# A change to a kernel

A Trainium2 kernel in raw Bass. Each change is traced through the code before it is run; then its result is given, and at the end why.

## The inputs

From the reference program:

~~~python
kernel_name = 'mk_xattn_ffn_d2_seqx_r4_fa2ed1'
~~~

The reference program's inputs, by name, type and shape:

~~~text
x: float32 [4, 1024, 256]
ctx_768: float32 [4, 77, 192]
mask_BxS2_bk0: bool [4, 77]
mask_BxS2_bf1: bool [4, 77]
L0_xattn_ln_x_g: float32 [192]
L0_xattn_ln_x_b: float32 [192]
L0_xattn_ln_l_g: float32 [256]
L0_xattn_ln_l_b: float32 [256]
L0_xattn_qn_g: float32 [64]
L0_xattn_kn_g: float32 [64]
L0_xattn_Wq: float32 [256, 256]
L0_xattn_Wkv: float32 [512, 192]
L0_xattn_Wlkv: float32 [512, 256]
L0_xattn_Wo: float32 [256, 256]
L0_xattn_bo: float32 [256]
L0_ffn_router_w: float32 [8, 256]
L0_ffn_w1: float32 [8, 1024, 256]
L0_ffn_b1: float32 [8, 1024]
L0_ffn_w2: float32 [8, 256, 1024]
L0_ffn_b2: float32 [8, 256]
L1_xattn_Wq: float32 [256, 256]
L1_xattn_Wk: float32 [192, 256]
L1_xattn_Wv: float32 [192, 256]
L1_xattn_Wo: float32 [256, 256]
L1_ffn_gate_w: float32 [256, 8]
L1_ffn_w1: float32 [8, 256, 512]
L1_ffn_w2: float32 [8, 256, 512]
L1_ffn_w3: float32 [8, 512, 256]
~~~

## The kernel

This version passes the check below. Parts that the changes do not touch are left out, as marked.

~~~python
from contextlib import ExitStack
import concourse.bass as bass
from concourse import mybir
F32 = mybir.dt.float32
F16 = mybir.dt.float16
I32 = mybir.dt.int32
U32 = mybir.dt.uint32
U8 = mybir.dt.uint8
ALU = mybir.AluOpType
ACT = mybir.ActivationFunctionType
AX = mybir.AxisListType
P = 128
B = 4
S = 1024
T = B * S // P
TB = S // P
D = 256
# ... lines 18 to 23 left out
H0, HD0 = 4, 64
# ... lines 25 to 29 left out
WS = 64.0
# ... lines 31 to 35 left out
    def sb(self, name, shape, dt=F32):
        return self.stack.enter_context(self.nc.sbuf_tensor(name, shape, dt))
    def ps(self, name, shape, dt=F32):
        return self.stack.enter_context(self.nc.psum_tensor(name, shape, dt))
    def sem(self, name):
        handle = self.nc.alloc_semaphore(name=name)
        self.own.append(handle)
        return handle
# ... lines 44 to 49 left out
def setup(nc, mem, g):
# ... lines 51 to 58 left out
    g.gain = mem.sb("gain", [P, HD0])
# ... lines 60 to 73 left out
def attention0_inputs(nc, g, a):
    with ExitStack() as st:
# ... lines 76 to 79 left out
        mv = m.sb("mv_c", [M, B, 2])
        ve = m.sb("ve_c", [M, B])
        rstd = m.sb("rstd_c", [M, B])
# ... lines 83 to 88 stand in the diff
        rn = m.sb("rn_c", [M, B * H0])
        kn = m.sb("kn_c", [M, B * H0, HD0])
        khl = m.sb("khl_c", [M, 2, B * H0, HD0], F16)
        mask = m.sb("mask_c", [M, B], U8)
        gq = m.sb("gq_row", [P, HD0])
        gk = m.sb("gk_row", [P, HD0])
# ... lines 95 to 106 left out
        v_step, p_step = m.sem("c_v_step"), m.sem("c_p_step")
        t_done, ev, kv_done, sq_done = m.sem("c_t_done"), m.sem("c_ev"), m.sem("c_kv"), m.sem("c_sq")
        x_step, ld_next = m.sem("c_x"), m.sem("ld_next")
# ... lines 110 to 115 stand in the diff
        def _(sp):
            sp.dma_start(ctx[:], a["ctx"].rearrange("b m d -> m b d")).then_inc(ld_ctx, 16)
            sp.wait_ge(ld_w, 32)
# ... lines 119 to 126 stand in the diff
            sp.wait_ge(ld_next, 16 * 5)
            for arrived in g.x_in:
                sp.wait_ge(arrived, 16)
        @block.scalar
        def _(act):
# ... lines 132 to 145 left out
            act.copy(g.ctxT[:, 0, :, 0:M], tr[:, 0, 0:B * M].rearrange("p (b m) -> p b m", b=B)).then_inc(ev, 1)
            act.copy(g.ctxT[0:DC - P, 1, :, 0:M],
# ... lines 148 to 150 left out
            act.activation(lnT[:, 0], tr[:, 2, 0:B * M].rearrange("p (b m) -> p b m", b=B), ACT.Identity,
                           bias=bx[:, 0:1], scale=gx[:, 0:1]).then_inc(ev, 1)
            act.activation(lnT[0:DC - P, 1], tr[0:DC - P, 3, 0:B * M].rearrange("p (b m) -> p b m", b=B),
                           ACT.Identity, bias=bx[0:DC - P, 1:2], scale=gx[0:DC - P, 1:2]).then_inc(ev, 1)
# ... lines 155 to 160 stand in the diff
                own_v = tr[0:M, b // 2, b % 2 * D:b % 2 * D + D].rearrange("p (h o d) -> p h o d", o=2, d=HD1)
                for o in range(2):
                    act.copy(g.v1[:, b, o:H1:2, o * HD1:(o + 1) * HD1], own_v[:, :, o, :]).then_inc(v1_ev, 1)
            act.wait_ge(v_step, 16)
            act.copy(khl[:, 0], kn[:]).then_inc(hi_done, 1)
            act.wait_ge(kt_done, 1)
            t16 = tr[:].bitcast(F16)
            for n in range(2):
                act.copy(g.kctx[:, n, :, 0:M],
# ... lines 170 to 172 left out
        def _(pool):
# ... lines 174 to 192 left out
            pool.tensor_tensor(rn[:], ss[:], g.neghalf[0:M, 0:B * H0], ALU.pow).then_inc(p_step, 1)
# ... lines 194 to 197 left out
        def _(dve):
# ... lines 199 to 209 left out
            dve.tensor_scalar(ve[:], mv[:, :, 1], LN_EPS, None, ALU.add).then_inc(v_step, 1)
            dve.wait_ge(p_step, 3)
            for b in range(B):
                dve.tensor_scalar(zc[:, b, :], ctx[:, b, :], mv[:, b, 0:1], rstd[:, b:b + 1],
                                  ALU.subtract, ALU.mult).then_inc(v_step, 1)
# ... lines 215 to 217 left out
            dve.tensor_reduce(odd[:], own[:].rearrange("p (r o) -> p o r", o=2), AX.X, ALU.add).then_inc(k1_step, 1)
            dve.wait_ge(k1_step, 2)
            dve.tensor_scalar(g.bias1[:], mask1[:], 1.0, -MASKED, ALU.subtract, ALU.mult).then_inc(k1_step, 1)
            for b in range(B - 1):
                token_rows(b)
            dve.wait_ge(sq_done, 1)
            dve.tensor_reduce(ss[:], sq[:].rearrange("p b (h d) -> p (b h) d", d=HD0), AX.X,
                              ALU.add).then_inc(v_step, 1)
            dve.wait_ge(v_step, 14)
            dve.tensor_scalar(ss[:], ss[:], 1.0 / HD0, RMS_EPS ** 2, ALU.mult, ALU.max).then_inc(v_step, 1)
# ... lines 228 to 233 stand in the diff
                              kv[:, :, 0:D].rearrange("p b (h d) -> p b h d", d=HD0),
                              rn[:].rearrange("p (b h o) -> p b h o", b=B, o=1).to_broadcast([M, B, H0, HD0]),
# ... lines 236 to 241 left out
            dve.tensor_scalar(g.shift[:, B:B + 1], gabs[:], -float(HD0), None, ALU.mult).then_inc(v_step, 1)
            dve.tensor_scalar(g.shift[0:M, 0:B], mask[:], 1.0, -MASKED, ALU.subtract, ALU.mult).then_inc(v_step, 1)
            dve.wait_ge(v_step, 20)
            dve.tensor_scalar(g.shift[0:M, 0:B], g.shift[0:M, 0:B], g.shift[0:M, B:B + 1], None,
                              ALU.add).then_inc(v_step, 1)
            dve.wait_ge(hi_done, 1)
            dve.tensor_tensor(khl[:, 1], kn[:], khl[:, 0], ALU.subtract).then_inc(v_step, 1)
# ... lines 249 to 253 left out
            for b in range(B):
                for hg in range(2):
                    dve.tensor_tensor(g.k1[:, b, hg], kT1[:, hg, b:b + 1, :].to_broadcast([P, 2, M]),
                                      odd[:].rearrange("p (o n) -> p o n", n=1).to_broadcast([P, 2, M]),
# ... lines 258 to 263 stand in the diff
                for _ in range(n):
                    pe.matmul(kv[:, 0, :], g.ident16[:, 0:M], g.blank[:].bitcast(F16).rearrange("p c d -> p (c d)")[:, 0:2 * D],
# ... lines 266 to 283 left out
            for b in range(B):
                pe.matmul(kv[:, b, :], lnT[:, 0, b, :], wkv[:, 0, :], start=True, stop=False)
                last = pe.matmul(kv[:, b, :], lnT[0:DC - P, 1, b, :], wkv[0:DC - P, 1, :], start=False, stop=True)
# ... lines 287 to 307 left out
def summarise(dve, g, run, t0, t1, twice):
# ... lines 309 to 311 left out
    dve.tensor_tensor(tmp[:, 0, :], stats[:, :, 1], stats[:, :, 4], ALU.add).then_inc(steps, 1)
    dve.tensor_tensor(tmp[:, 1, :], stats[:, :, 1], stats[:, :, 4], ALU.subtract).then_inc(steps, 1)
    dve.tensor_tensor(tmp[:, 2, :], stats[:, :, 2], stats[:, :, 5], ALU.add).then_inc(steps, 1)
# ... lines 315 to 318 left out
    dve.scalar_tensor_tensor(tmp[:, 0, :], tmp[:, 3, :], D / 4, tmp[:, 2, :], ALU.mult, ALU.add).then_inc(steps, 1)
    dve.wait_ge(steps, seen + 6)
    grow, eps = (1.0 + LN_EPS, LN_EPS ** 2) if twice else (1.0, LN_EPS)
    dve.tensor_scalar(ve, tmp[:, 0, :], grow / D, eps, ALU.mult, ALU.add).then_inc(steps, 1)
# ... lines 323 to 325 left out
def attention0(nc, g, a):
    HALF = S // 2
    KT = TB + 1
    UNITS = 4
    STEPS = UNITS * KT
# ... lines 331 to 335 left out
    pieces_at = {(b, j): 2 + len(BESIDE) * b + i for b in range(B - 1) for i, j in enumerate(BESIDE)}
    pieces_at.update({(B - 1, j): TB * B - 3 + i for i, j in enumerate((5, 9, 13))})
    ROWS_AFTER = 4
    with ExitStack() as st:
# ... lines 340 to 345 stand in the diff
        rn = m.sb("rn0", [P, 2, 2 * H0])
        qk = m.sb("qk0", [P, 2, 2 * H0, HD0])
        hl = m.sb("hl0", [P, 2, 2, 2 * H0, HD0], F16)
        turned = m.sb("turned", [P, 2, 2, 2, 2, KEYS], F16)
        v = m.sb("v0", [P, 2, KT, D])
        pr = m.sb("probs", [P, 4, 2, HALF])
# ... lines 352 to 357 stand in the diff
        split = m.sb("w_split0", [P, 2, 2, PIECE], F16)
        lo = m.ps("lower_banks", [P, 4, 512])
# ... lines 360 to 363 left out
        t3 = [hi[:].bitcast(F16)[:, i, :].rearrange("p (h t) -> p h t", t=P) for i in range(2)]
        zT_turn = hi[:, 0, 0:2 * P].rearrange("p (k t) -> p k t", k=2)
        pden = hi[:, 1, :]
        py = hi[:, 1, :].rearrange("p (c d) -> p c d", c=2)
# ... lines 368 to 370 left out
        def qk_bank(t):
            return lo[:, 1 + t % 3, :] if t < TB else mid[:, 1, :]
        def v_bank(t):
            return mid[:, t % 2, 0:D] if t < TB else hi[:, 1, 0:D]
        def parts_bank(t):
            return t3[t % 2] if t < TB else t3[0]
        def y_bank(x):
            return spare_py if x == UNITS * B - 1 else py
        def queries(b, part, pair):
            return turned[:, b % 2, 0, part, pair, :]
        def keys(b, part, pair):
            return turned[:, b % 2, 1, part, pair, :]
        z_done, t1_done, e1_done, mm_done = m.sem("l_z"), m.sem("l_t1"), m.sem("l_e1"), m.sem("l_mm")
        sq_done, v_ev, ss_done, rn_done, qk_done = m.sem("l_sq"), m.sem("l_v"), m.sem("l_ss"), m.sem("l_rn"), m.sem("l_qk")
        hi_done, lo_done, t3_done, e3_done = m.sem("l_hi"), m.sem("l_lo"), m.sem("l_t3"), m.sem("l_e3")
        n_done, bo_done, vc_done = m.sem("l_n"), m.sem("l_bo"), m.sem("l_vc")
# ... lines 387 to 392 stand in the diff
        second_kept = m.sem("a_second")
        recycle(nc, g, m)
# ... lines 395 to 398 left out
        def pipeline(stages):
            for s in range(-1, TB + LAG):
                for stage, lag, start in stages:
                    if start <= s - lag < TB:
                        stage(s - lag)
        def turned_at(b, j):
            return b < B - 1 and j % 2 == 0 and j // 2 < TB
        def projected_at(b, j):
            return b < B - 1 and j % 2 == 1 and 0 < j < 2 * TB
        def parted_at(b, j):
            return b < B - 1 and j % 2 == 1 and 0 <= (j - 3) // 2 < TB
        DEN_AT = {0: -1, 6: 0, 10: 1, 16: 2}
        OUT_AT = {2: -2, 4: -1, 12: 0, 14: 1}
        def den_of(b, j):
            u = UNITS * b + DEN_AT[j] if j in DEN_AT else -1
            return u if u >= 0 else None
        def out_of(b, j):
            x = UNITS * b + OUT_AT[j] if j in OUT_AT else -1
            return x if x >= 0 else None
        def units_before(b, j):
            return UNITS * b - 1 + sum(at < j for at in DEN_AT)
# ... lines 420 to 422 left out
        def _(sp):
# ... lines 424 to 441 left out
            def x_rows(b):
                sp.wait_ge(x_done, UNITS * (b + 1))
# ... lines 444 to 464 left out
        def _(pe):
            def turn_z(t):
                pe.wait_ge(z_done, t + 1)
                if 1 <= t < TB:
                    pe.wait_ge(e1_done, t)
                if t >= TB:
                    pe.wait_ge(e3_done, t if t % TB == 0 else t - 1)
                for k in range(2):
# ... lines 473 to 479 stand in the diff
                if 2 <= t < TB:
                    pe.wait_ge(v_ev, t - 1)
                if t >= TB:
# ... lines 483 to 492 stand in the diff
                pe.wait_ge(lo_done, t + 1)
                if 2 <= t < TB:
                    pe.wait_ge(e3_done, t - 1)
                if t >= TB:
                    pe.wait_ge(e1_done, t + 1 if t % TB == TB - 1 else t + 2)
                for what in range(2):
                    for part in range(2):
                        for pair in range(2):
                            h = what * H0 + 2 * pair
                            last = pe.transpose(parts_bank(t)[:, 4 * what + 2 * part + pair, :],
                                                hl[:, t % 2, part, h:h + 2, :].rearrange("p o d -> p (o d)"), g.ident16[:])
                last.then_inc(t3_done, 1)
            def scores(n):
                b, s = divmod(n, STEPS)
                u, k = divmod(s, KT)
                half, pair = divmod(u, 2)
                if n >= 2:
                    pe.wait_ge(e_done, n - 1)
                else:
                    pe.wait_ge(e1_done, TB)
                    pe.wait_ge(qk_done, TB - 1 + n)
# ... lines 514 to 517 left out
                for product, (kp, qp) in enumerate(((0, 0), (0, 1), (1, 0))):
                    for j in range(2):
                        dims = slice(j * HD0, (j + 1) * HD0)
                        last = pe.matmul(sc[0:rows(k), n % 2, j, :], keys(b, kp, pair)[dims, k * P:k * P + rows(k)],
                                         queries(b, qp, pair)[dims, half * HALF:(half + 1) * HALF],
                                         start=(product == 0), stop=(product == 2))
                last.then_inc(s_done, 1)
            def values(n):
                b, s = divmod(n, STEPS)
                u, k = divmod(s, KT)
                pair = u % 2
                pe.wait_ge(e_done, n + 1)
                if n == 0:
                    pe.wait_ge(v_ev, TB)
                if k == 0 and n > 0:
                    pe.wait_ge(ou_done, UNITS * b + u)
                for j in range(2):
                    h = 2 * pair + j
                    last = pe.matmul(po[j * HD0:(j + 1) * HD0, :], v[0:rows(k), b % 2, k, h * HD0:(h + 1) * HD0],
                                     pr[0:rows(k), n % 4, j, :], start=(k == 0), stop=(k == KT - 1))
                last.then_inc(pv_done, 1)
            def denominators(u, tile, added):
                pe.wait_ge(acc_done, TB * (u + 1))
                pe.wait_ge(v_ev, tile)
                if u > 0:
                    pe.wait_ge(r_done, u)
                if added > 0:
                    pe.wait_ge(x_done, added)
                for j in range(2):
                    last = pe.matmul(pden[j * HD0:(j + 1) * HD0, :], g.ones[:, 0:HD0], acc[:, u % 2, j, :],
# ... lines 548 to 554 stand in the diff
                    pe.wait_ge(x_done, x)
# ... lines 556 to 563 stand in the diff
                if turned_at(b, j):
                    turn_z(tile)
                if den_of(b, j) is not None:
                    denominators(den_of(b, j), tile, outputs_before(b, j))
                if out_of(b, j) is not None:
                    output(out_of(b, j), tile, units_before(b, j))
                if projected_at(b, j):
                    if units_before(b, j) > 0:
                        pe.wait_ge(r_done, units_before(b, j))
# ... lines 573 to 580 stand in the diff
            project(1)
            pipeline([(turn_z, 0, 2), (project, 1, 2), (turn_parts, 4, 0),
                      (lambda l: l >= TB - 2 and scores(l - TB + 2), 3, 0)])
            for b in range(B):
                for j in range(SLOTS):
                    n = STEPS * b + 2 * j
                    if n:
                        scores(n + 1)
                    if n + 2 < STEPS * B:
                        scores(n + 2)
# ... lines 591 to 596 stand in the diff
            pe.wait_ge(x_done, UNITS * B)
        @block.scalar
        def _(act):
# ... lines 600 to 616 stand in the diff
                    act.wait_ge(t3_done, t - 1)
                act.copy(hl[:, t % 2, 0], qk[:, t % 2]).then_inc(hi_done, 1)
            def parts_out(t):
                act.wait_ge(t3_done, t + 1)
                at = t % TB * P
                act.copy(turned[:, t // TB % 2, :, :, :, at:at + P].rearrange("p w f n t -> p (w f n) t"), parts_bank(t)
                         ).then_inc(e3_done, 1)
            def weight_high(q):
                act.wait_ge(w_ld[q % 2], 16 * (q // 2) + 16)
                act.wait_ge(w_kept[q % 2], 16 * (q // 2) + 16)
                act.mul(split[:, q % 2, 0, :], raw[:, q % 2, :], WS).then_inc(w_hi, 1)
# ... lines 628 to 640 left out
            def product_out(u):
                act.wait_ge(pv_done, KT * (u + 1))
                if u >= 2:
                    act.wait_ge(o_done, u - 1)
                act.copy(raw_o[:, u % 2, :], po).then_inc(ou_done, 1)
            def inverse(u):
                act.wait_ge(den_done, u + 1)
                if u >= 2:
                    act.wait_ge(o_done, u - 1)
# ... lines 650 to 655 stand in the diff
            squares(1)
            pipeline([(high, 3, 0), (gain_and_shift, 0, 2), (squares, 1, 2), (parts_out, 4, 0),
                      (lambda l: l in pieces_head and weight_high(pieces_head[l]), 1, 0),
                      (lambda l: l >= TB - 2 and exponentials(l - TB + 2), 4, 0)])
            for b in range(B):
                for j in range(SLOTS):
                    n = STEPS * b + 2 * j
# ... lines 663 to 670 stand in the diff
                        product_out(UNITS * b + (2 * j + 1) // KT - 1)
                    if turned_at(b, j):
                        gain_and_shift(tile)
                    if den_of(b, j) is not None:
                        inverse(den_of(b, j))
                    if projected_at(b, j):
# ... lines 677 to 687 stand in the diff
                pool.wait_ge(ss_done, 2 * t + 2)
                pool.tensor_tensor(rn[:, i, :], ss[:, i, :], g.neghalf[:, 0:2 * H0], ALU.pow).then_inc(rn_done, 1)
                pool.wait_ge(z_done, t + 1)
                pool.tensor_tensor(g.x[:, t, :], g.x[:, t, :], bo[:], ALU.add).then_inc(bo_done, 1)
            for b in range(B):
                pool.wait_ge(mm_done, b * TB + 1)
# ... lines 694 to 700 left out
        def _(dve):
            def center(t):
                if t >= 2:
                    dve.wait_ge(t1_done, t - 1)
                dve.tensor_scalar(z[:, t % 2, :], g.x[:, t, :], g.mean[:, t:t + 1], g.rstd[:, t:t + 1],
                                  ALU.subtract, ALU.mult).then_inc(z_done, 1)
            def sums(t):
                i = t % 2
                dve.wait_ge(sq_done, t + 1)
                dve.tensor_reduce(ss[:, i, :], sq[:, i, :].rearrange("p (h d) -> p h d", d=HD0), AX.X,
                                  ALU.add).then_inc(ss_done, 1)
                dve.wait_ge(ss_done, 2 * t + 1)
                dve.tensor_scalar(ss[:, i, :], ss[:, i, :], 1.0 / HD0, RMS_EPS ** 2, ALU.mult, ALU.max).then_inc(ss_done, 1)
            def norm(t):
                i = t % 2
# ... lines 716 to 728 stand in the diff
                dve.tensor_tensor(hl[:, i, 1], qk[:, i], hl[:, i, 0], ALU.subtract).then_inc(lo_done, 1)
            def sum_up(n):
# ... lines 731 to 734 left out
                if k == 1:
                    if U >= 2:
                        dve.wait_ge(den_done, U - 1)
                    dve.tensor_tensor(acc[:, U % 2], pr[:, (n - 1) % 4], pr[:, n % 4], ALU.add).then_inc(acc_done, 1)
                else:
                    dve.wait_ge(acc_done, TB * U + k - 1)
                    r = rows(k)
                    dve.tensor_tensor(acc[0:r, U % 2], acc[0:r, U % 2], pr[0:r, n % 4], ALU.add).then_inc(acc_done, 1)
# ... lines 743 to 758 stand in the diff
            def weight_low(q):
                dve.wait_ge(w_hi, q + 1)
                dve.scalar_tensor_tensor(split[:, q % 2, 1, :], raw[:, q % 2, :], WS, split[:, q % 2, 0, :],
# ... lines 762 to 768 stand in the diff
            for b in range(B):
# ... lines 770 to 799 stand in the diff
def hold(eng, g, sem, value):
    eng.wait_ge(sem, value)
# ... lines 802 to 820 left out
def route(nc, g, layer):
# ... lines 822 to 825 left out
    with ExitStack() as st:
# ... lines 827 to 838 left out
        after, ecol, odd_col = m.sb(nm("after"), [P, NT, E]), m.sb(nm("ecol"), [P, NT]), m.sb(nm("odd_col"), [P, NT])
# ... lines 840 to 931 left out
        def _(act):
            def copy_out(t):
# ... lines 934 to 936 left out
                act.copy(zTs[:, t % 2], pz[t % 2][:, 0:2, :]).then_inc(ev, 1)
            def token_high(t):
                if t % TB == 0:
                    act.wait_ge(g.x_home, 16 * (B * layer + t // TB + 1))
                act.copy(parts[:, t, 0:D], z[:, t % R, :]).then_inc(hi_done, 1)
# ... lines 942 to 954 left out
            for n in range(0, SETS, 2):
# ... lines 956 to 965 left out
                act.activation(lane_hot[0][:], apart[:], ACT.Relu, bias=g.ones[:, 0:1], scale=-1.0).then_inc(lane_act, 1)
# ... lines 967 to 971 left out
        def _(dve):
            def center(t):
                if t >= R:
                    dve.wait_ge(t_done, t - R + 1)
                dve.tensor_scalar(z[:, t % R, :], g.x[:, t, :], g.mean[:, t:t + 1], g.rstd[:, t:t + 1],
                                  ALU.subtract, ALU.mult).then_inc(z_done, 1)
# ... lines 978 to 986 left out
            def choose(b):
# ... lines 988 to 999 left out
                dve.tensor_tensor(wk[:, ts, :], oh0[:, ts, :], oh1[:, ts, :], ALU.add).then_inc(chosen, 1)
                if b == B - 1:
                    dve.wait_ge(chosen, B)
                    for e in range(E):
                        dve.tensor_tensor_scan(passed[:, 1:T + 1, e], g.ones[:, 0:T], wk[:, :, e], 0.0,
                                               ALU.mult, ALU.add).then_inc(scanned, 1)
                step(dve.tensor_tensor(l2[:, ts, :], lg[:, ts, :], over_e(m0[:, ts], TB), ALU.subtract))
                dve.tensor_tensor(sm[:, ts], m1[:, ts], m0[:, ts], ALU.subtract).then_inc(shifted, 1)
# ... lines 1008 to 1102 left out
def experts(nc, g, a, layer):
# ... lines 1104 to 1127 left out
    with ExitStack() as st:
# ... lines 1129 to 1142 left out
        py = [m.ps(nm(f"pyt{i}"), [P, 2, D]) for i in range(C)]
# ... lines 1144 to 1306 left out
        def _(act):
            def weight_high(j):
                act.wait_ge(w_ld[j % 2], 16 * (j // 2 + 1))
                act.wait_ge(w_kept[j % 2], 16 * (j // 2 + 1))
                act.mul(split[:, j % 2, 0, :], raw[:, j % 2, :], WS).then_inc(w_hi, 1)
# ... lines 1312 to 1323 left out
            def high(i, q):
                n = len(units(i)) // cols[i] * blocks[i] + q
                act.wait_ge(g_done if layer else act_done, n + 1)
                if q == 0 and finished(i):
                    act.wait_ge(dn_done, finished(i))
                act.copy(hh[:, i % 2, per[i] * q:per[i] * q + per[i], 0:cols[i] * P],
                         parted(hidden(gt if layer else h32, n), i)).then_inc(hi_done, 1)
# ... lines 1331 to 1342 left out
        def _(dve):
            def weight_low(j):
                dve.wait_ge(w_hi, j + 1)
                dve.scalar_tensor_tensor(split[:, j % 2, 1, :], raw[:, j % 2, :], WS, split[:, j % 2, 0, :],
                                         ALU.mult, ALU.subtract).then_inc(w_lo, 1)
# ... lines 1348 to 1360 left out
            def low(i, q):
                n = len(units(i)) // cols[i] * blocks[i] + q
                if q == 0 and finished(i):
                    dve.wait_ge(dn_done, finished(i))
                dve.wait_ge(hi_done, n + 1)
                own = (slice(None), i % 2, slice(per[i] * q, per[i] * q + per[i]), slice(0, cols[i] * P))
                dve.tensor_tensor(hl[own], parted(hidden(gt if layer else h32, n), i), hh[own], ALU.subtract
                                  ).then_inc(lo_done, 1)
            def result(i):
# ... lines 1370 to 1375 left out
                for c in range(cols[i]):
# ... lines 1377 to 1379 left out
                    if layer == 0:
                        dve.scalar_tensor_tensor(ysb[:, i % 2, c:c + 1, :], y[:, 0:1, :], 1.0 / WS,
                                                 b2[:, bass.ds(e, 1), :], ALU.mult, ALU.add).then_inc(ybias, 1)
# ... lines 1383 to 1407 left out
def attention1(nc, g, a, at):
# ... lines 1409 to 1413 left out
    with ExitStack() as st:
# ... lines 1415 to 1423 left out
        oT = m.sb("oT1", [P, 2, P])
# ... lines 1425 to 1435 left out
        s_done, add_done, max_done, sub_done, e_done = (m.sem("b_" + n) for n in ("s", "add", "max", "sub", "e"))
        sum_done, r_done, n_done = (m.sem("b_" + n) for n in ("sum", "r", "n"))
        pt_done, pt_ev, v_done, o_done, o_ev, y_done, x_done, st_done = (
# ... lines 1439 to 1455 left out
        def _(sp):
# ... lines 1457 to 1465 left out
            for b in range(B):
                sp.wait_ge(x_done, TB * (b + 1))
# ... lines 1468 to 1471 left out
        def _(pe):
# ... lines 1473 to 1476 left out
            def body(base, b0, c, live):
# ... lines 1478 to 1505 left out
                if live(d):
# ... lines 1507 to 1509 left out
                    if d > 0:
                        pe.wait_ge(x_done, t)
# ... lines 1512 to 1518 left out
                    last.then_inc(o_done, 1)
# ... lines 1520 to 1533 left out
                if live(d):
# ... lines 1535 to 1539 left out
                    last.then_inc(y_done, 1)
            steps(pe, body)
        @block.scalar
        def _(act):
# ... lines 1544 to 1547 left out
            act.dma_start(at.wo[:], a["Wo1"].rearrange("(k p) n -> p k n", p=P)).then_inc(ld_o, 16)
            def body(base, b0, c, live):
# ... lines 1550 to 1556 left out
                if live(c):
                    t = base + c
                    act.wait_ge(t_done, t + 1)
                    act.copy(zT[:], front[:, 0:2, :]).then_inc(zT_ev, 1)
                d = c - LAG
                if live(d):
                    t = base + d
                    for n in range(4):
                        act.wait_ge(pt_done, 4 * t + n + 1)
                        act.copy(pT[:, d % 2, 4 * n:4 * n + 4, :], pt[:, n % 2]).then_inc(pt_ev, 1)
                if live(c):
                    t = base + c
                    act.wait_ge(q_done, t + 1)
                    act.copy(qT[:], front[:, 2:4, :]).then_inc(q_ev, 1)
                if live(d):
                    act.wait_ge(o_done, base + d + 1)
                    act.copy(oT[:].rearrange("p n t -> p (n t)"), back[:, 0:2 * P]).then_inc(o_ev, 1)
# ... lines 1574 to 1586 left out
        def _(pool):
            def body(base, b0, c, live):
# ... lines 1589 to 1599 left out
                if live(c - 1):
                    i = (c - 1) % SLOT
                    pool.wait_ge(max_done, base + c)
                    pool.tensor_tensor(s[:, i], s[:, i], per_key(mx[:, i, :]), ALU.subtract).then_inc(sub_done, 1)
            steps(pool, body)
        @block.vector
        def _(dve):
            def center(base, c):
# ... lines 1608 to 1612 left out
                dve.tensor_scalar(z[:, c % 2:c % 2 + 1, :], g.x[:, bass.ds(t, 1), :], mv[:, i, 0:1],
                                  rstd[:, i:i + 1], ALU.subtract, ALU.mult).then_inc(z_done, 1)
# ... lines 1615 to 1617 left out
            def with_eps(base, c):
                t, i = base + c, c % R
                dve.wait_ge(agg_done, t + 1)
                dve.tensor_scalar(ve[:, i:i + 1], mv[:, i, 1:2], LN_EPS, None, ALU.add).then_inc(ve_done, 1)
# ... lines 1622 to 1626 left out
            def body(base, b0, c, live):
# ... lines 1628 to 1630 left out
                if live(c - 1):
# ... lines 1632 to 1637 left out
                    dve.tensor_tensor(s[:, i].rearrange("p (n j) m -> p n j m", n=C),
                                      psc[:, :, 0:4 * M].rearrange("p n (j m) -> p n j m", m=M),
                                      at.bias[:, bass.ds(b0 + (c - 1) // TB, 1), :].rearrange("p (n o) m -> p n o m", n=1)
                                      .to_broadcast([P, C, 4, M]), ALU.add).then_inc(add_done, 1)
                d = c - LAG - 1
                if live(d):
                    t = base + d
                    dve.wait_ge(y_done, t + 1)
                    xt = g.x[:, bass.ds(t, 1), :]
                    dve.tensor_tensor(xt, xt, back[:, 0:D].rearrange("p (o d) -> p o d", o=1), ALU.add).then_inc(x_done, 1)
                    dve.wait_ge(x_done, t + 1)
                    dve.bn_stats(g.stats[:, bass.ds(t, 1), :], xt).then_inc(st_done, 1)
                if live(c - 3):
                    i, t = (c - 3) % SLOT, base + c - 3
                    dve.wait_ge(e_done, t + 1)
                    dve.tensor_reduce(sm[:, i, :], s[:, i], AX.X, ALU.add).then_inc(sum_done, 1)
# ... lines 1654 to 1695 left out
def program(nc, a, out):
# ... lines 1697 to 1700 left out
    g.zrows = nc.dram_tensor("token_parts", [B * S + SPARE, 2 * D], F16, kind="Internal").ap()
    g.rows = [nc.dram_tensor("token_rows", [B * S + SPARE, D], F32, kind="Internal").ap(), out]
    g.spare = [r[B * S:B * S + SPARE, :] for r in g.rows]
    g.parts = [nc.dram_tensor(f"weight_parts{i}", [P, 2, E, n], F16, kind="Internal").ap()
               for i, n in enumerate((4 * PIECE, 3 * PIECE))]
# ... lines 1706 to 1712 left out
    with ExitStack() as whole:
        mem = Mem(nc, whole)
        setup(nc, mem, g)
        with ExitStack() as st:
# ... lines 1717 to 1719 left out
            g.v1 = m.sb("v1_made", [M, B, H1, 32])
            g.bias1 = m.sb("bias1_made", [P, B, M])
# ... lines 1722 to 1732 stand in the diff
        def block_of(w, part, e, offset, n):
            return w[:, part, bass.ds(e, 1), offset:offset + n].rearrange("p o n -> p (o n)")
        with ExitStack() as st:
            wB = Mem(nc, st).sb("weights_b", [P, 2, E, (F0 // P) * D], F16)
# ... lines 1737 to 1742 left out
        with ExitStack() as st:
# ... lines 1744 to 1749 left out
            at.wo = m.sb("wo1", [P, 2, D])
            attention1(nc, g, a, at)
        g.phase = "e1_"
        with ExitStack() as st:
            w3 = Mem(nc, st).sb("weights_3", [P, 2, E, (F1 // P) * D], F16)
# ... lines 1755 to 1770 left out
~~~

## The check

Each version is built for the chip and then run in the instruction-level simulator with its race detector on. The run must end, and the outputs must be finite and agree with the reference within bounds. A version can fail by a data race, a semaphore race, a deadlock, NaN or inf, wrong values, a read of memory that it has not written, or a refusal by the build. The simulator fills memory that was never written with NaN and refuses most reads of bytes that still belong to an earlier tile.

## Change 1, to the kernel above

~~~diff
--- before.py
+++ after.py
@@ -83,6 +83,8 @@
         lnT = m.sb("lnT_c", [P, 2, B, M])
         gx = m.sb("gx", [P, 2])
         bx = m.sb("bx", [P, 2])
+        wqkv = m.sb("wqkv", [P, 2, 3 * D])
+        wo0 = m.sb("wo0", [P, 2, D])
         wkv = m.sb("wkv", [P, 2, 2 * D])
         sq = m.sb("sq_c", [M, B, D])
         ss = m.sb("ss_c", [M, B * H0])
@@ -110,6 +112,7 @@
         hi_done, kt_done, kt_ev = m.sem("c_hi"), m.sem("c_ktd"), m.sem("c_ktev")
         ld_second, made, v1_mm, k1_mm = m.sem("k_ld"), m.sem("k_made"), m.sem("k_vmm"), m.sem("k_kmm")
         v1_ev, k1_step, k1_done = m.sem("k_vev"), m.sem("k_step"), m.sem("k_bd")
+        w_high, w_low = m.sem("c_w_high"), m.sem("c_w_low")
         recycle(nc, g, m)
         block = st.enter_context(nc.Block())
         @block.sync
@@ -119,8 +122,8 @@
             for i in range(B):
                 sp.dma_start(g.x[:, i * TB:(i + 1) * TB, :],
                              a["x"][i * S:(i + 1) * S, :].rearrange("(t p) d -> p t d", p=P)).then_inc(g.x_in[i], 16)
-            sp.dma_start(g.wqkv[:], a["WqkvT"].rearrange("(k p) n -> p k n", p=P)).then_inc(ld_next, 16)
-            sp.dma_start(g.wo[:], a["WoT"].rearrange("(k p) n -> p k n", p=P)).then_inc(ld_next, 16)
+            sp.dma_start(wqkv[:], a["WqkvT"].rearrange("(k p) n -> p k n", p=P)).then_inc(ld_next, 16)
+            sp.dma_start(wo0[:], a["WoT"].rearrange("(k p) n -> p k n", p=P)).then_inc(ld_next, 16)
             sp.dma_start(g.gl[:], a["ln_l_g"].rearrange("(k p) -> p k", p=P), allow_slow_non_contiguous=True).then_inc(ld_next, 16)
             sp.dma_start(g.bl[:], a["ln_l_b"].rearrange("(k p) -> p k", p=P), allow_slow_non_contiguous=True).then_inc(ld_next, 16)
             sp.dma_start(g.bo[:], a["bo"].partition_broadcast(P)).then_inc(ld_next, 16)
@@ -155,6 +158,9 @@
             act.wait_ge(kv_done, 1)
             act.activation(sq[:], kv[:, :, 0:D], ACT.Square).then_inc(sq_done, 1)
             act.copy(g.vctx[:], kv[:, :, D:2 * D]).then_inc(sq_done, 1)
+            act.wait_ge(ld_next, 16 * 5)
+            act.mul(g.wqkv[:, 0], wqkv[:], WS).then_inc(w_high, 1)
+            act.mul(g.wo[:, 0], wo0[:], WS).then_inc(w_high, 1)
             act.wait_ge(v1_mm, 1)
             act.wait_ge(made, 1)
             for b in range(B):
@@ -228,6 +234,9 @@
             token_rows(B - 1)
             dve.wait_ge(x_step, T)
             summarise(dve, g, 1, 0, T, True)
+            dve.wait_ge(w_high, 2)
+            dve.scalar_tensor_tensor(g.wqkv[:, 1], wqkv[:], WS, g.wqkv[:, 0], ALU.mult, ALU.subtract).then_inc(w_low, 1)
+            dve.scalar_tensor_tensor(g.wo[:, 1], wo0[:], WS, g.wo[:, 0], ALU.mult, ALU.subtract).then_inc(w_low, 1)
             dve.wait_ge(p_step, 4)
             dve.wait_ge(sq_done, 2)
             dve.tensor_tensor(kn[:].rearrange("p (b h) d -> p b h d", b=B),
@@ -258,6 +267,7 @@
                                       ALU.mult).then_inc(k1_done, 1)
             dve.wait_ge(k1_done, 2 * B)
             dve.wait_ge(v_step, 22)
+            dve.wait_ge(w_low, 2)
         @block.tensor
         def _(pe):
             def keep_going(n):
@@ -340,6 +350,7 @@
         m = Mem(nc, st)
         z = m.sb("z0", [P, 2, D])
         lnT = m.sb("lnT0", [P, 2, 2, P])
+        ln16 = m.sb("ln_parts", [P, 2, 2, 2, P], F16)
         w, gl, bl, bo, wo = g.wqkv, g.gl, g.bl, g.bo, g.wo
         sq = m.sb("sq0", [P, 2, 2 * D])
         ss = m.sb("ss0", [P, 2, 2 * H0])
@@ -352,6 +363,7 @@
         acc = m.sb("acc", [P, 2, 2, HALF])
         raw_o = m.sb("raw_o", [P, 2, HALF])
         oT = m.sb("oT0", [P, 2, HALF])
+        o16 = m.sb("o_parts", [P, 2, 2, HALF], F16)
         rden = m.sb("rden", [P, 2, HALF])
         cshift = m.sb("cshift", [M, B])
         raw = m.sb("w_raw0", [P, 2, PIECE])
@@ -387,6 +399,7 @@
         s_done, e_done, pv_done = m.sem("a_s"), m.sem("a_e"), m.sem("a_pv")
         acc_done, den_done, r_done, inv_done = m.sem("a_acc"), m.sem("a_den"), m.sem("a_r"), m.sem("a_inv")
         ou_done = m.sem("a_ou")
+        ln_hi, ln_lo, o_hi, o_lo = m.sem("l_lnhi"), m.sem("l_lnlo"), m.sem("a_ohi"), m.sem("a_olo")
         o_done, y_done, x_done, st_done = m.sem("a_o"), m.sem("a_y"), m.sem("a_x"), m.sem("a_st")
         w_ld, w_kept = ([m.sem(f"a_{n}{i}") for i in range(2)] for n in ("w_ld", "w_kept"))
         w_hi, w_lo = m.sem("a_w_hi"), m.sem("a_w_lo")
@@ -473,7 +486,8 @@
                     last = pe.transpose(zT_of(t)[:, k, :], z[:, t % 2, k * P:(k + 1) * P], g.ident[:])
                 last.then_inc(t1_done, 1)
             def project(t):
-                pe.wait_ge(e1_done, t + 1)
+                pe.wait_ge(ln_hi, t + 1)
+                pe.wait_ge(ln_lo, t + 1)
                 if 3 <= t < TB:
                     pe.wait_ge(qk_done, t - 2)
                     pe.wait_ge(sq_done, t - 2)
@@ -483,10 +497,11 @@
                     pe.wait_ge(qk_done, t)
                     pe.wait_ge(sq_done, t)
                     pe.wait_ge(v_ev, t)
-                for k in range(2):
-                    pe.matmul(qk_bank(t), lnT[:, t % 2, k, :], w[:, k, 0:2 * D], start=(k == 0), stop=(k == 1))
-                for k in range(2):
-                    last = pe.matmul(v_bank(t), lnT[:, t % 2, k, :], w[:, k, 2 * D:], start=(k == 0), stop=(k == 1))
+                for bank, columns in ((qk_bank(t), slice(0, 2 * D)), (v_bank(t), slice(2 * D, 3 * D))):
+                    for k in range(2):
+                        for product, (lp, wp) in enumerate(((0, 0), (0, 1), (1, 0))):
+                            last = pe.matmul(bank, ln16[:, t % 2, lp, k, :], w[:, wp, k, columns],
+                                             start=(k == 0 and product == 0), stop=(k == 1 and product == 2))
                 last.then_inc(mm_done, 1)
             def turn_parts(t):
                 pe.wait_ge(hi_done, t + 1)
@@ -548,7 +563,8 @@
                                      start=True, stop=True)
                 last.then_inc(den_done, 1)
             def output(x, tile, inverted):
-                pe.wait_ge(o_done, 2 * (x // 2) + 2)
+                pe.wait_ge(o_hi, 2 * (x // 2) + 2)
+                pe.wait_ge(o_lo, 2 * (x // 2) + 2)
                 pe.wait_ge(v_ev, tile)
                 pe.wait_ge(r_done, inverted)
                 if 0 < x < UNITS * B - 1:
@@ -556,8 +572,9 @@
                 for c in range(2):
                     tok = (2 * (x % 2) + c) * P
                     for pair in range(2):
-                        last = pe.matmul(y_bank(x)[:, c, :], oT[:, pair, tok:tok + P], wo[:, pair, :],
-                                         start=(pair == 0), stop=(pair == 1))
+                        for product, (op, wp) in enumerate(((0, 0), (0, 1), (1, 0))):
+                            last = pe.matmul(y_bank(x)[:, c, :], o16[:, op, pair, tok:tok + P], wo[:, wp, pair, :],
+                                             start=(pair == 0 and product == 0), stop=(pair == 1 and product == 2))
                 last.then_inc(y_done, 1)
             def between(b, j):
                 tile = min(TB * (b + 1) + j // 2, TB * B)
@@ -573,8 +590,6 @@
                     if outputs_before(b, j) > 0:
                         pe.wait_ge(x_done, outputs_before(b, j))
                     project(tile)
-                if parted_at(b, j):
-                    turn_parts(TB * (b + 1) + (j - 3) // 2)
             turn_z(0)
             turn_z(1)
             project(0)
@@ -591,6 +606,8 @@
                     values(n)
                     between(b, j)
                     values(n + 1)
+                    if parted_at(b, j):
+                        turn_parts(TB * (b + 1) + (j - 3) // 2)
             denominators(UNITS * B - 1, TB * B, UNITS * B - 2)
             output(UNITS * B - 2, TB * B, UNITS * B)
             output(UNITS * B - 1, TB * B, UNITS * B)
@@ -600,17 +617,21 @@
             def gain_and_shift(t):
                 act.wait_ge(t1_done, t + 1)
                 if t >= 2:
-                    act.wait_ge(mm_done, t - 1)
+                    act.wait_ge(ln_lo, t - 1)
                 for k in range(2):
                     last = act.activation(lnT[:, t % 2, k, :], zT_of(t)[:, k, :], ACT.Identity, bias=bl[:, k:k + 1],
                                           scale=gl[:, k:k + 1])
                 last.then_inc(e1_done, 1)
+                act.wait_ge(e1_done, t + 1)
+                if t >= 2:
+                    act.wait_ge(mm_done, t - 1)
+                act.copy(ln16[:, t % 2, 0], lnT[:, t % 2]).then_inc(ln_hi, 1)
             def squares(t):
                 act.wait_ge(mm_done, t + 1)
                 if t >= 2:
                     act.wait_ge(ss_done, 2 * t - 2)
-                act.activation(sq[:, t % 2, :], qk_bank(t), ACT.Square).then_inc(sq_done, 1)
-                act.copy(v[:, t // TB % 2, t % TB, :], v_bank(t)).then_inc(v_ev, 1)
+                act.activation(sq[:, t % 2, :], qk_bank(t), ACT.Square, scale=1.0 / WS).then_inc(sq_done, 1)
+                act.mul(v[:, t // TB % 2, t % TB, :], v_bank(t), 1.0 / WS).then_inc(v_ev, 1)
             def high(t):
                 act.wait_ge(n_done, t + 1)
                 if t >= 2:
@@ -650,6 +671,11 @@
                 act.activation(rden[:, u % 2, :], pden, ACT.Ln).then_inc(r_done, 1)
                 act.wait_ge(r_done, u + 1)
                 act.activation(rden[:, u % 2, :], rden[:, u % 2, :], ACT.Exp, scale=-1.0).then_inc(inv_done, 1)
+            def output_high(u):
+                act.wait_ge(o_done, u + 1)
+                if u >= 2:
+                    act.wait_ge(y_done, 2 * (u // 2))
+                act.copy(o16[:, 0, u % 2], oT[:, u % 2]).then_inc(o_hi, 1)
             gain_and_shift(0)
             gain_and_shift(1)
             squares(0)
@@ -663,8 +689,6 @@
                     tile = TB * (b + 1) + j // 2
                     if n:
                         exponentials(n + 1)
-                    if parted_at(b, j):
-                        high(TB * (b + 1) + (j - 3) // 2)
                     if n + 2 < STEPS * B:
                         exponentials(n + 2)
                     if (2 * j + 1) % KT == 0:
@@ -677,11 +701,16 @@
                         squares(tile)
                     if (b, j) in pieces_at:
                         weight_high(pieces_at[b, j])
+                    if den_of(b, j - 1) is not None:
+                        output_high(den_of(b, j - 1))
                     if parted_at(b, j):
                         parts_out(TB * (b + 1) + (j - 3) // 2)
+                    if parted_at(b, j + 1):
+                        high(TB * (b + 1) + (j - 2) // 2)
                     if (2 * j + 2) % KT == 0:
                         product_out(UNITS * b + (2 * j + 2) // KT - 1)
             inverse(UNITS * B - 1)
+            output_high(UNITS * B - 1)
         @block.gpsimd
         def _(pool):
             def root(t, i):
@@ -716,13 +745,16 @@
                 dve.wait_ge(rn_done, t + 1)
                 if t >= 2:
                     dve.wait_ge(hi_done, t - 1)
-                dve.tensor_tensor(qk[:, i], qk_bank(t).rearrange("p (h d) -> p h d", d=HD0),
-                                  rn[:, i, :].rearrange("p (h o) -> p h o", o=1).to_broadcast([P, 2 * H0, HD0]),
-                                  ALU.mult).then_inc(qk_done, 1)
+                dve.scalar_tensor_tensor(qk[:, i], qk_bank(t).rearrange("p (h d) -> p h d", d=HD0), 1.0 / WS,
+                                         rn[:, i, :].rearrange("p (h o) -> p h o", o=1).to_broadcast([P, 2 * H0, HD0]),
+                                         ALU.mult, ALU.mult).then_inc(qk_done, 1)
                 dve.wait_ge(qk_done, t + 1)
                 dve.tensor_tensor(qk[:, i, 0:H0, :], qk[:, i, 0:H0, :],
                                   g.gain[:].rearrange("p (o d) -> p o d", o=1).to_broadcast([P, H0, HD0]),
                                   ALU.mult).then_inc(n_done, 1)
+            def ln_low(t):
+                dve.wait_ge(ln_hi, t + 1)
+                dve.tensor_tensor(ln16[:, t % 2, 1], lnT[:, t % 2], ln16[:, t % 2, 0], ALU.subtract).then_inc(ln_lo, 1)
             def low(t):
                 i = t % 2
                 dve.wait_ge(hi_done, t + 1)
@@ -743,16 +775,17 @@
             def normalise(u):
                 dve.wait_ge(inv_done, u + 1)
                 dve.wait_ge(ou_done, u + 1)
-                if u % 2 == 0 and u > 0:
-                    dve.wait_ge(y_done, u)
                 dve.tensor_tensor(oT[:, u % 2, :], raw_o[:, u % 2, :], rden[:, u % 2, :], ALU.mult).then_inc(o_done, 1)
+            def output_low(u):
+                dve.wait_ge(o_hi, u + 1)
+                dve.tensor_tensor(o16[:, 1, u % 2], oT[:, u % 2], o16[:, 0, u % 2], ALU.subtract).then_inc(o_lo, 1)
             def residual(x):
                 b, i = divmod(x, UNITS)
                 dve.wait_ge(bo_done, TB * b + TB)
                 dve.wait_ge(y_done, x + 1)
                 t = b * TB + 2 * i
                 xt = g.x[:, t:t + 2, :]
-                dve.tensor_tensor(xt, xt, y_bank(x), ALU.add).then_inc(x_done, 1)
+                dve.scalar_tensor_tensor(xt, y_bank(x), 1.0 / WS, xt, ALU.mult, ALU.add).then_inc(x_done, 1)
                 dve.wait_ge(x_done, x + 1)
                 for c in range(2):
                     dve.bn_stats(g.stats[:, t + c, :], g.x[:, t + c, :]).then_inc(st_done, 1)
@@ -762,7 +795,9 @@
                                          ALU.mult, ALU.subtract).then_inc(w_lo, 1)
             center(0)
             center(1)
-            pipeline([(center, -1, 2), (low, 3, 0), (norm, 2, 0), (sums, 1, 0),
+            ln_low(0)
+            ln_low(1)
+            pipeline([(center, -1, 2), (low, 3, 0), (norm, 2, 0), (ln_low, 0, 2), (sums, 1, 0),
                       (lambda l: l in pieces_head and weight_low(pieces_head[l]), 1, 0)])
             center(TB)
             sum_up(1)
@@ -770,30 +805,35 @@
                 for j in range(SLOTS):
                     n = STEPS * b + 2 * j
                     tile = TB * (b + 1) + j // 2
+                    if den_of(b, j - 1) is not None:
+                        normalise(den_of(b, j - 1))
+                    if parted_at(b, j):
+                        low(TB * (b + 1) + (j - 3) // 2)
                     if n:
                         sum_up(n + 1)
                     if projected_at(b, j) and tile + 1 < TB * (b + 2):
                         center(tile + 1)
-                    if parted_at(b, j):
-                        low(TB * (b + 1) + (j - 3) // 2)
                     if projected_at(b, j - 1):
                         norm(tile - 1)
                     if n + 2 < STEPS * B:
                         sum_up(n + 2)
-                    if den_of(b, j - 1) is not None:
-                        normalise(den_of(b, j - 1))
+                    if turned_at(b, j):
+                        ln_low(tile)
                     if out_of(b, j) is not None:
                         residual(out_of(b, j))
                     if projected_at(b, j):
                         sums(tile)
                     if (b, j) in pieces_at:
                         weight_low(pieces_at[b, j])
+                    if den_of(b, j - 1) is not None:
+                        output_low(den_of(b, j - 1))
                     if (b, j) == (B - 1, 6):
                         dve.wait_ge(st_done, LAST)
                         summarise(dve, g, 2, 0, LAST, False)
                 if b < B - 2:
                     center(TB * (b + 2))
             normalise(UNITS * B - 1)
+            output_low(UNITS * B - 1)
             residual(UNITS * B - 2)
             residual(UNITS * B - 1)
             dve.wait_ge(st_done, T)
@@ -1722,11 +1762,11 @@
             g.kctx = m.sb("kctx", [P, 2, 2 * B, MP], F16)
             g.vctx = m.sb("vctx", [M, B, D])
             g.blank = m.sb("blank", [P, C, D])
-            g.wqkv = m.sb("wqkv", [P, 2, 3 * D])
+            g.wqkv = m.sb("wqkv_parts", [P, 2, 2, 3 * D], F16)
             g.gl = m.sb("gl", [P, 2])
             g.bl = m.sb("bl", [P, 2])
             g.bo = m.sb("bo_row", [P, D])
-            g.wo = m.sb("wo0", [P, 2, D])
+            g.wo = m.sb("wo_parts", [P, 2, 2, D], F16)
             attention0_inputs(nc, g, a)
             attention0(nc, g, a)
         wA = mem.sb("weights_a", [P, 2, E, 2 * F0], F16)
~~~

### Trace

1. Hunks in order.
   - Inputs: new F32 `wqkv`, `wo0`, new `w_high`, `w_low`. The two DMAs land in them. ACT writes part 0 of `g.wqkv`, `g.wo`; DVE writes part 1 and waits `w_low` 2 at the end.
   - `attention0`: new `ln16`, `o16`, and `ln_hi`, `ln_lo`, `o_hi`, `o_lo`.
   - PE: `project` and `output` take three fp16 products; `turn_parts` moves behind `values(n + 1)`.
   - ACT: `gain_and_shift` gains a copy; `squares` and `v` are scaled by 1/64; `output_high` is new; `high` moves one slot earlier, to the end.
   - DVE: `norm` and `residual` use `scalar_tensor_tensor`; `ln_low`, `output_low` are new; `normalise` and `low` move to the front of a slot; the `y_done` wait leaves `normalise`.
   - `program`: `g.wqkv` is F16 `[P, 2, 2, 3 * D]`, `g.wo` F16 `[P, 2, 2, D]`.

2. Are the weight parts written before use? SP's five `ld_next` DMAs give 80, and ACT waits `16 * 5`, the full sum, so no partial count passes. `act.mul(g.wqkv[:, 0], wqkv[:], WS)` covers [P, 2, 768] on both sides. DVE waits `w_high` 2, so its reads of `wqkv`, `wo0` and the high parts follow the loads. `dve.wait_ge(w_low, 2)` stands before the block ends. No cycle shows: ACT gets there after `kv_done`, which PE reaches from early DVE work, and SP's printed x and weight loads need nothing from these new steps. `v_step` counts are untouched.

3. Is the scaling consistent? w is times 64, so the qk bank is times 64. Square with `scale=1.0 / WS` squares x/64·64 back to the true value. `norm` computes bank × 1/WS × rn. `v` is multiplied by 1/WS. `residual` computes y × 1/WS + xt. The context path uses its own F32 `wkv`, unscaled. Products (0,0), (0,1), (1,0) drop only low × low. The values agree.

4. Accumulation in `project`: the loop is bank outermost, so qk runs its six matmuls with one start and one stop before the v group begins. In `output`, each c finishes six before the next starts; both c share a bank, but the first group is complete when the second start clears bits. The Trainium skill's PSUM page says clearing touches bits and not data, so the finished half survives.

5. Operands: `norm` has one PSUM input and an SBUF broadcast; `residual` has `y_bank` in PSUM and `xt` in SBUF, shapes [P, 2, 256]. One PSUM input each is legal. The new fp16 outputs go to SBUF only.

6. `lnT` and `ln16` reuse. `gain_and_shift(t)` waits `ln_lo` t − 1, so `ln_low(t − 2)` has read `lnT[t % 2]`; PE reads `lnT` no more. ACT then waits its own `e1_done` t + 1, and `mm_done` t − 1 before overwriting `ln16[t % 2, 0]`. `ln_low(t)` waits `ln_hi` t + 1, which follows that `mm_done`, so part 1 is also free. For t = 2 the values are 1 and 1.

7. Prologue hang? DVE does center 0, 1, `ln_low` 0, 1; ACT does gain 0, 1, squares 0, 1; PE does turn 0, 1, project 0, 1. `project(0)` needs `ln_lo` 1, available. At s = 2 DVE's `ln_low(2)` needs gain(2), needing `turn_z(2)`, which needs `center(2)` from s = 1. At s = 3 `project(2)` needs `ln_lo` 3 from s = 2; ACT `squares(2)` follows it, and DVE `sums(2)` comes after `ln_low(3)`, whose gain(3) stands before `squares(2)`. At s = 4 `project(3)` needs `qk_done` 1 from norm(0) at s = 2. Each wait points at an earlier place.

8. Main loop, m-th tile t = 8(b+1)+m. Even slot 2m: PE `turn_z`, ACT gain, DVE `ln_low` after `sum_up(n + 2)`. That sum needs `exponentials(n + 2)`, placed before gain. Odd slot 2m+1: `project` needs `ln_lo` from 2m, and DVE `sums` needs ACT `squares`, which needs `project`. No return edge.

9. Does moving `high` close a loop? `high(t)` sits at the end of ACT slot 2m+2 and needs `norm(t)`, in DVE slot 2m+2, which needs `sums(t)` of slot 2m+1. It needs `t3_done` t − 1, i.e. `turn_parts(t − 2)` at PE slot 2m−1. DVE `low(t)` opens slot 2m+3, PE `turn_parts(t)` closes it, and ACT `parts_out(t)` is late there. `values(n + 1)` in front needs only exponentials early in the slot and `ou_done`. With SLOTS 18, k = 0 at n+1 falls on j = 4 and 13, where `product_out` stands before any of these ACT waits. At j = 17 `parts_out` precedes the last `product_out`; `values(35)` on PE precedes both, and `values(36)` wants that `ou_done` only in the next slot 0. Closed.

10. Bank hi[:, 0] serves `zT_turn` and `t3[0]`. `turn_parts(t)` waits `e1_done` t + 2, gain of tile t + 1 at slot 2m+2. The next `turn_z(t + 2)` at slot 2m+4 waits `e3_done` t + 1, `parts_out(t)` at 2m+3. Both orders remain after the move.

11. The removed `y_done` wait: `normalise(u)` overwrites `oT[u % 2]`, whose readers are now `output_high(u − 2)` and `output_low(u − 2)`. The latter waited `o_hi` u − 1 earlier on DVE. So for ACT's read the wait is replaced; DVE's own read is behind `normalise`'s wait for `inv_done` u + 1, through `den_done` and `acc_done`. `output_high(u)` waits `y_done` 2·(u//2): u = 4 wants 4, outputs 0 to 3, from slots 12, 14, then 2, 4; `output_high(4)` is at slot 7.

12. Output timing: `output(4b)` at j = 12 wants `o_hi`, `o_lo` 4b+2; unit 4b+1 is finished at j = 11. `output(4b − 2)` at j = 2 wants 4b; unit 4b−1 is finished at j = 1, after inverse at j = 0. DVE `output_low` follows `sums` in that slot, ACT `output_high` follows `squares`, so their order matches. `residual` at j = 2, 4, 12, 14 precedes every PE wait for `x_done`. Tail: `denominators(15)`, inverse, normalise, `output_high(15)`, `output_low(15)`, then outputs 14 and 15 want 16 of each. Reached.

13. Space: `g.wqkv` and `g.wo` keep 6,144 and 2,048 bytes. `ln16` adds 2,048, `o16` 4,096; the inputs scope adds 8,192 for a while. Left-out sizes prevent a total. The new names in the printed lines do not clash.

14. Nothing found survives. The riskiest new access is `normalise` overwriting `oT` without `y_done`; `dve.wait_ge(o_hi, u + 1)` in `output_low` closes it against `output_high`'s read, and `normalise`'s own wait for `inv_done` against `output_low`'s read. The remaining risk lies in left-out lines. The forecast is a pass.

Verdict before the run: it passes the check (chance of passing: 85 in 100).

### Result

The version passed the check. It also gave the right result on a Trainium2 chip.

## Why change 1 passed

A near version deadlocked:

~~~text
DeadlockException: Deadlock detected!
simulate(): machine quiescent with 21 timeline(s) still parked — deadlock:
  core 0 I-1519: parked on SemWait { wait: SyncWait { sync_type: semaphore, id: 162, ant_name: Some("a_olo"), wait_mode: sem_ge_imm, wait_value: Some(4), wait_reg: None }, receive_overhead_ns: 12 }
  core 0 I-3902: parked on SemWait { wait: SyncWait { sync_type: semaphore, id: 151, ant_name: Some("a_s"), wait_mode: sem_ge_imm, wait_value: Some(44), wait_reg: None }, receive_overhead_ns: 4 }
[cut]
~~~

From that version to this one (the hunks that bear on the fault; 4 others are left out):

~~~diff
--- before.py
+++ after.py
@@ -808,12 +808,10 @@
                     if den_of(b, j - 1) is not None:
                         normalise(den_of(b, j - 1))
-                    if den_of(b, j - 2) is not None:
-                        output_low(den_of(b, j - 2))
+                    if parted_at(b, j):
+                        low(TB * (b + 1) + (j - 3) // 2)
                     if n:
                         sum_up(n + 1)
                     if projected_at(b, j) and tile + 1 < TB * (b + 2):
                         center(tile + 1)
-                    if parted_at(b, j):
-                        low(TB * (b + 1) + (j - 3) // 2)
                     if projected_at(b, j - 1):
                         norm(tile - 1)
@@ -828,4 +826,6 @@
                     if (b, j) in pieces_at:
                         weight_low(pieces_at[b, j])
+                    if den_of(b, j - 1) is not None:
+                        output_low(den_of(b, j - 1))
                     if (b, j) == (B - 1, 6):
                         dve.wait_ge(st_done, LAST)
@@ -833,5 +833,4 @@
                 if b < B - 2:
                     center(TB * (b + 2))
-            output_low(UNITS * B - 2)
             normalise(UNITS * B - 1)
             output_low(UNITS * B - 1)
~~~

Every wait on `o_lo` needs one `output_low` per unit, so the place that could most easily break is the last slot of a batch. `STEPS` is 36 and a slot takes two steps, so `j` runs from 0 to 17 (`SLOTS` itself is left out). `DEN_AT` puts denominators at 0, 6, 10 and 16. The line `if den_of(b, j - 1) is not None:` before `output_low` reaches all four, at 1, 7, 11 and 17.

The near version called `output_low(den_of(b, j - 2))`. The unit at 16 needed slot 18, which no batch has. Its tail call `output_low(UNITS * B - 2)` made up for the last batch alone, so unit 2 was skipped.

Units 0, 1 and 3 bring `a_olo` to 3. `output(2)`, in batch 1 at slot 2, waits for 2·(2//2)+2 = 4: the parked `a_olo` wait. ACT's `a_s` wait for 44 likely belongs to step 43, whose scores PE issues in slot 3. DVE is likely parked in `residual(2)`; the message is cut there.

The rule comes from the code: each increment that a wait counts must be issued. The run does not show whether the moves of `high`, `turn_parts` and `low` were needed too.

The trace in hindsight. The forecast was right. Steps 11 and 12 bear most on the outcome. Step 12 counts the output waits and places units 4b+1 and 4b−1 at slots 11 and 1, but never places unit 4b+2, whose denominator is at slot 16 and whose `output_low` lands in the last slot, 17. That is exactly the unit the near version lost, so the deciding count was left undone.

Steps 7 to 10 found no wait cycle, and the run agrees. Step 9 used 18 slots, although the definition of `SLOTS` is left out; the 36 steps support it. Step 13 left the space total open because sizes are missing; the build that passed settles it.

To carry over. When a per-unit call is issued at a fixed slot offset inside a per-batch loop, add the offset to the last scheduled slot and check that it stays within the loop in every batch. Then count the calls against the largest semaphore value waited for.
